# A change to a kernel

A Trainium2 kernel in Tile for eight cores. Each change is traced through the code before it is run; then its result is given, and at the end why.

## The reference

~~~python
import numpy as np
import jax
import jax.numpy as jnp
def _softmax(x, axis=-1):
    return jax.nn.softmax(x, axis=axis)
def _gelu(x):
    return jax.nn.gelu(x, approximate=True)
def _silu(x):
    return jax.nn.silu(x)
def _sigmoid(x):
    return jax.nn.sigmoid(x)
def _layernorm(x, axis=-1, eps=1e-05):
    m = jnp.mean(x, axis=axis, keepdims=True)
    v = jnp.var(x, axis=axis, keepdims=True)
    return (x - m) / jnp.sqrt(v + eps)
def _scatter_add(tgt, idx, src, axis=0):
    return tgt.at[idx].add(src)
def _segment_sum(src, seg, n):
    return jax.ops.segment_sum(src, seg, n)
kernel_name = 'mk_adj_preln_d1_adj_r2_899ddf'
def setup_float32(seed: int=0):
    np.random.seed(seed)
    _w = jnp.asarray
    def _rec_inputs():
        import jax
        import jax.numpy as jnp
        _gk = jax.random.key(0)
        x = 7.22e-05 + 1 * jax.random.normal(jax.random.fold_in(_gk, 1), (4096, 512), jnp.float32)
        _a = jax.random.bernoulli(jax.random.fold_in(_gk, 2), 0.000976562, (4096, 4096))
        _af = _a.astype(jnp.float32)
        adj = _af
        return (x, adj)
    x, adj = _rec_inputs()
    def _L0_gnn_setup():
        import jax, jax.numpy as jnp
        import numpy as np
        N = 4096
        D = 512
        key = jax.random.key(0)
        ks = jax.random.split(key, 13)
        w_scale = 1.0 / np.sqrt(D)
        inp = {'query': jax.random.normal(ks[0], (N, D), dtype=jnp.float32), 'key': jax.random.normal(ks[1], (N, D), dtype=jnp.float32), 'value': jax.random.normal(ks[2], (N, D), dtype=jnp.float32), 'adj_matrix': jax.random.randint(ks[3], (N, N), 0, 2).astype(jnp.float32), 'Wq': jax.random.normal(ks[4], (D, D), dtype=jnp.float32) * w_scale, 'bq': jax.random.normal(ks[5], (D,), dtype=jnp.float32) * 0.01, 'Wk': jax.random.normal(ks[6], (D, D), dtype=jnp.float32) * w_scale, 'bk': jax.random.normal(ks[7], (D,), dtype=jnp.float32) * 0.01, 'Wv': jax.random.normal(ks[8], (D, D), dtype=jnp.float32) * w_scale, 'bv': jax.random.normal(ks[9], (D,), dtype=jnp.float32) * 0.01, 'Wm': jax.random.normal(ks[10], (D, D), dtype=jnp.float32) * w_scale, 'bm': jax.random.normal(ks[11], (D,), dtype=jnp.float32) * 0.01}
        return inp
    _L0_gnn_all = _L0_gnn_setup()
    _L0_gnn_in = {k: v for k, v in _L0_gnn_all.items() if k in ('key', 'value', 'Wq', 'bq', 'Wk', 'bk', 'Wv', 'bv', 'Wm', 'bm')}
    del _L0_gnn_all
    return {'x': x, 'adj': adj, 'L0_gnn_key': _L0_gnn_in['key'], 'L0_gnn_value': _L0_gnn_in['value'], 'L0_gnn_Wq': _L0_gnn_in['Wq'], 'L0_gnn_bq': _L0_gnn_in['bq'], 'L0_gnn_Wk': _L0_gnn_in['Wk'], 'L0_gnn_bk': _L0_gnn_in['bk'], 'L0_gnn_Wv': _L0_gnn_in['Wv'], 'L0_gnn_bv': _L0_gnn_in['bv'], 'L0_gnn_Wm': _L0_gnn_in['Wm'], 'L0_gnn_bm': _L0_gnn_in['bm']}
def reference_float32(x, adj, L0_gnn_key, L0_gnn_value, L0_gnn_Wq, L0_gnn_bq, L0_gnn_Wk, L0_gnn_bk, L0_gnn_Wv, L0_gnn_bv, L0_gnn_Wm, L0_gnn_bm):
    import jax
    import jax.numpy as jnp
    def _L0_gnn_ref(query, key, value, adj_matrix, Wq, bq, Wk, bk, Wv, bv, Wm, bm):
        import jax, jax.numpy as jnp
        import numpy as np
        N = 4096
        D = 512
        q = query @ Wq.T + bq
        k = key @ Wk.T + bk
        v = value @ Wv.T + bv
        scale = q.shape[0] ** 0.5
        scores = jnp.einsum('nd,md->nm', q, k) / scale
        adj_scores = scores * adj_matrix
        adj_scores = jnp.where(jnp.abs(adj_scores) < 1e-05, -1000000000.0, adj_scores)
        prob = jax.nn.softmax(adj_scores, axis=-1)
        x = jnp.einsum('nm,md->nd', prob, v)
        return x @ Wm.T + bm
    h = jnp.maximum(_layernorm(x, axis=-1), 0.0)
    x = x + _L0_gnn_ref(h, L0_gnn_key, L0_gnn_value, adj, L0_gnn_Wq, L0_gnn_bq, L0_gnn_Wk, L0_gnn_bk, L0_gnn_Wv, L0_gnn_bv, L0_gnn_Wm, L0_gnn_bm)
    return x
_drawn_inputs = setup_float32
def setup_float32(seed=0):
    import zlib
    import numpy as np
    out = dict(_drawn_inputs(seed))
    spreads = {}
    factors = {'L0_gnn_bq': 45.838, 'L0_gnn_bk': 64.0, 'L0_gnn_bv': 6.794, 'L0_gnn_bm': 6.348}
    for name, (base, spread) in spreads.items():
        noise = np.random.default_rng([zlib.crc32(name.encode()), seed]).standard_normal(out[name].shape)
        drawn = base * np.exp(spread * noise) if base else spread * noise
        out[name] = jnp.asarray(drawn.astype(out[name].dtype))
    for name, factor in factors.items():
        out[name] = (out[name] * factor).astype(out[name].dtype)
    return out
def setup_inputs():
    return {k: jnp.asarray(v).astype(jnp.bfloat16) for k, v in setup_float32(0).items()}
def reference(**inputs):
    out = reference_float32(**{k: v.astype(jnp.float32) for k, v in inputs.items()})
    return jax.tree.map(lambda v: v.astype(jnp.bfloat16), out)
~~~

## The kernel

This version passes the check below.

~~~python
import concourse.bass as bass
from concourse import mybir
from concourse.masks import make_identity
CORES = ("core_a", "core_b", "hbm")
def input_shard_spec():
    return {"x": (CORES, None), "adj": (CORES, None)}
def kernel(tc, ins, outs):
    nc = tc.nc
    bf = mybir.dt.bfloat16
    f32 = mybir.dt.float32
    ALU = mybir.AluOpType
    ACT = mybir.ActivationFunctionType
    P = 128
    N, D = 4096, 512
    NB = 4
    DC = D // P
    W = 1024
    NJ = N // W
    out = outs[0]
    x, adj = ins["x"], ins["adj"]
    key, value = ins["L0_gnn_key"], ins["L0_gnn_value"]
    Wq, bq = ins["L0_gnn_Wq"], ins["L0_gnn_bq"]
    Wk, bk = ins["L0_gnn_Wk"], ins["L0_gnn_bk"]
    Wv, bv = ins["L0_gnn_Wv"], ins["L0_gnn_bv"]
    Wm, bm = ins["L0_gnn_Wm"], ins["L0_gnn_bm"]
    import contextlib
    with contextlib.ExitStack() as st:
        const = st.enter_context(tc.sbuf_pool(name="const", bufs=1))
        work = st.enter_context(tc.sbuf_pool(name="work", bufs=2))
        zpool = st.enter_context(tc.sbuf_pool(name="zpool", bufs=2))
        ps_s = st.enter_context(tc.psum_pool(name="ps_s", bufs=2))
        ps_u = st.enter_context(tc.psum_pool(name="ps_u", bufs=2))
        ps_m = st.enter_context(tc.psum_pool(name="ps_m", bufs=2))
        x_sb = const.tile([P, NB, D], bf, name="x_sb")
        nc.scalar.dma_start(out=x_sb[:], in_=x[:, :].rearrange("(b p) d -> p b d", p=P))
        WqT = const.tile([P, DC, D], bf, name="WqT", tag="wA")
        nc.sync.dma_start_transpose(out=WqT[:], in_=Wq[:, :])
        Wk_sb = const.tile([P, DC, D], bf, name="Wk_sb", tag="wB")
        nc.scalar.dma_start(out=Wk_sb[:], in_=Wk[:, :].rearrange("(c p) d -> p c d", p=P))
        bq_sb = const.tile([P, DC], bf, name="bq_sb")
        bk_sb = const.tile([P, DC], bf, name="bk_sb")
        bv_sb = const.tile([P, DC], bf, name="bv_sb")
        with nc.allow_non_contiguous_dma(reason="bias columns"):
            nc.gpsimd.dma_start(out=bq_sb[:], in_=bq[:].rearrange("(c p) -> p c", p=P))
            nc.gpsimd.dma_start(out=bk_sb[:], in_=bk[:].rearrange("(c p) -> p c", p=P))
            nc.gpsimd.dma_start(out=bv_sb[:], in_=bv[:].rearrange("(c p) -> p c", p=P))
        keyT = []
        adj_sb = [const.tile([P, N], bf, name=f"adj{b}", tag=f"adj{b}") for b in range(NB)]
        for j in range(NJ):
            kt = const.tile([P, DC, W], bf, name=f"keyT{j}")
            nc.sync.dma_start_transpose(out=kt[:], in_=key[j * W:(j + 1) * W, :])
            keyT.append(kt)
        for b in range(NB):
            nc.gpsimd.dma_start(out=adj_sb[b][:], in_=adj[b * P:(b + 1) * P, :])
        val = []
        for j in range(4):
            vt = const.tile([P, 8, D], bf, name=f"val{j}")
            nc.gpsimd.dma_start(out=vt[:], in_=value[j * 1024:(j + 1) * 1024, :].rearrange("(c p) d -> p c d", p=P))
            val.append(vt)
        bm_bc = const.tile([P, D], bf, name="bm_bc")
        nc.gpsimd.dma_start(out=bm_bc[:], in_=bm[:].partition_broadcast(P))
        ident = const.tile([P, P], bf, name="ident")
        make_identity(nc, ident[:])
        stats = const.tile([P, NB, 6], f32, name="stats")
        mv = const.tile([P, NB, 2], f32, name="mv")
        rstd = const.tile([P, NB], f32, name="rstd")
        nmr = const.tile([P, NB], f32, name="nmr")
        for b in range(NB):
            nc.vector.bn_stats(out=stats[:, b, :], in_=x_sb[:, b, :])
            nc.vector.bn_aggr(out=mv[:, b, :], in_=stats[:, b, :])
        eps = const.tile([P, 1], f32, name="eps")
        nc.vector.memset(eps[:], 1e-5)
        nc.scalar.activation(rstd[:], mv[:, :, 1], ACT.Sqrt, bias=eps[:])
        nc.vector.reciprocal(rstd[:], rstd[:])
        nc.vector.scalar_tensor_tensor(out=nmr[:], in0=mv[:, :, 0], scalar=-1.0, in1=rstd[:], op0=ALU.mult, op1=ALU.mult)
        hT = const.tile([P, DC, D], bf, name="hT", tag="hT")
        for b in range(NB):
            h = work.tile([P, D], bf, name="h")
            nc.scalar.activation(h[:], x_sb[:, b, :], ACT.Relu, bias=nmr[:, b:b + 1], scale=rstd[:, b:b + 1])
            pt = ps_m.tile([P, D], bf, name="pt")
            for c in range(DC):
                nc.tensor.transpose(pt[:, c * P:(c + 1) * P], h[:, c * P:(c + 1) * P], ident[:])
            nc.vector.tensor_copy(hT[:, :, b * P:(b + 1) * P], pt[:].rearrange("p (c n) -> p c n", c=DC))
        qT = const.tile([P, DC, D], bf, name="qT")
        for oc in range(DC):
            pq = ps_u.tile([P, D], f32, name="pu")
            for c in range(DC):
                nc.tensor.matmul(pq[:], WqT[:, c, oc * P:(oc + 1) * P], hT[:, c, :], start=c == 0, stop=c == DC - 1)
            nc.vector.tensor_scalar(qT[:, oc, :], pq[:], bq_sb[:, oc:oc + 1], None, op0=ALU.add)
        qkT = const.tile([P, DC, D], bf, name="qkT")
        for kc in range(DC):
            pq = ps_u.tile([P, D], f32, name="pu")
            for c in range(DC):
                nc.tensor.matmul(pq[:], Wk_sb[:, c, kc * P:(kc + 1) * P], qT[:, c, :], start=c == 0, stop=c == DC - 1)
            nc.vector.tensor_scalar(qkT[:, kc, :], pq[:], 1.0 / 64.0, None, op0=ALU.mult)
        cst = const.tile([P, NB], f32, name="cst")
        pc = ps_m.tile([P, NB], f32, name="pt")
        for b in range(NB):
            for c in range(DC):
                nc.tensor.matmul(pc[:, b:b + 1], qT[:, c, b * P:(b + 1) * P], bk_sb[:, c:c + 1], start=c == 0, stop=c == DC - 1)
        nc.vector.tensor_scalar(cst[:], pc[:], 1.0 / 64.0, None, op0=ALU.mult)
        PT = [None] * NB
        zb = [None] * NB
        mx = const.tile([P, NB, NJ], f32, name="mx")
        nm = const.tile([P, NB], f32, name="nm")
        sm = const.tile([P, NB, NJ], f32, name="sm")
        rinv = const.tile([P, NB], f32, name="rinv")
        def scores(b, j):
            if j == 0:
                zb[b] = zpool.tile([P, N], bf, name="zb", bufs=3)
            ps = ps_s.tile([P, W], f32, name="ps")
            for half in range(W // 512):
                for c in range(DC):
                    nc.tensor.matmul(ps[:, half * 512:(half + 1) * 512], qkT[:, c, b * P:(b + 1) * P],
                                     keyT[j][:, c, half * 512:(half + 1) * 512], start=c == 0, stop=c == DC - 1)
            t = work.tile([P, W], bf, name="t")
            nc.vector.scalar_tensor_tensor(out=t[:], in0=ps[:], scalar=cst[:, b:b + 1], in1=adj_sb[b][:, j * W:(j + 1) * W],
                                           op0=ALU.add, op1=ALU.mult)
            a = work.tile([P, W], bf, name="a")
            nc.scalar.activation(a[:], t[:], ACT.Abs)
            nc.vector.tensor_scalar(a[:], a[:], 1e-5, -1e9, op0=ALU.is_lt, op1=ALU.mult)
            nc.vector.tensor_tensor_reduce(out=zb[b][:, j * W:(j + 1) * W], in0=t[:], in1=a[:], scale=1.0,
                                           scalar=-3e38 if j == 0 else mx[:, b, j - 1:j], op0=ALU.add, op1=ALU.max,
                                           accum_out=mx[:, b, j:j + 1])
        def softmax(b):
            nc.vector.tensor_scalar(nm[:, b:b + 1], mx[:, b, NJ - 1:NJ], -1.0, None, op0=ALU.mult)
            PT[b] = zpool.tile([P, N // P, P], bf, name="PT", bufs=3)
            for j in range(NJ):
                p = work.tile([P, W], bf, name="p")
                nc.scalar.activation(p[:], zb[b][:, j * W:(j + 1) * W], ACT.Exp, bias=nm[:, b:b + 1],
                                     accum_out=sm[:, b, j:j + 1])
                nc.sync.dma_start_transpose(out=PT[b][:, j * 8:(j + 1) * 8, :], in_=p[:])
            nc.vector.reduce_sum(rinv[:, b:b + 1], sm[:, b, :], axis=mybir.AxisListType.X)
            nc.vector.reciprocal(rinv[:, b:b + 1], rinv[:, b:b + 1])
        Wv_sb = const.tile([P, DC, D], bf, name="Wv_sb", tag="wB")
        nc.gpsimd.dma_start(out=Wv_sb[:], in_=Wv[:, :].rearrange("(c p) d -> p c d", p=P))
        WmT = const.tile([P, DC, D], bf, name="WmT", tag="hT")
        nc.sync.dma_start_transpose(out=WmT[:], in_=Wm[:, :])
        B = const.tile([P, DC, D], bf, name="B", tag="wA")
        bv_bc = const.tile([P, DC, P], bf, name="bv_bc")
        def fold_out():
            for ic in range(DC):
                pb = ps_u.tile([P, D], f32, name="pu")
                for c in range(DC):
                    nc.tensor.matmul(pb[:], Wv_sb[:, c, ic * P:(ic + 1) * P], WmT[:, c, :], start=c == 0, stop=c == DC - 1)
                nc.scalar.copy(B[:, ic, :], pb[:])
            pb = ps_u.tile([P, D], f32, name="pu")
            for c in range(DC):
                nc.vector.tensor_copy(bv_bc[:, c, :], bv_sb[:, c:c + 1].to_broadcast([P, P]))
                nc.tensor.matmul(pb[:], bv_bc[:, c, :], WmT[:, c, :], start=c == 0, stop=c == DC - 1)
            brow = const.tile([P, D], f32, name="brow")
            nc.vector.tensor_tensor(out=brow[:], in0=pb[:], in1=bm_bc[:], op=ALU.add)
            for b in range(NB):
                nc.gpsimd.tensor_tensor(out=xb[:, b, :], in0=x_sb[:, b, :], in1=brow[:], op=ALU.add)
        xb = const.tile([P, NB, D], f32, name="xb")
        groups = [list(range(8))]
        def attend(b):
            pu = ps_u.tile([P, D], f32, name="pu")
            for m in range(N // P):
                nc.tensor.matmul(pu[:], PT[b][:, m, :], val[m // 8][:, m % 8, :], start=m == 0, stop=m == N // P - 1)
            u = work.tile([P, D], bf, name="u")
            nc.vector.tensor_scalar(u[:], pu[:], rinv[:, b:b + 1], None, op0=ALU.mult)
            pt = ps_m.tile([P, D], bf, name="pt")
            for c in range(DC):
                nc.tensor.transpose(pt[:, c * P:(c + 1) * P], u[:, c * P:(c + 1) * P], ident[:])
            uT = work.tile([P, D], bf, name="uT")
            nc.vector.tensor_copy(uT[:], pt[:])
            po = ps_m.tile([P, D], f32, name="pt")
            for c in range(DC):
                nc.tensor.matmul(po[:], uT[:, c * P:(c + 1) * P], B[:, c, :], start=c == 0, stop=c == DC - 1)
            mine = work.tile([P, D], bf, name="mine")
            nc.vector.tensor_tensor(out=mine[:], in0=po[:], in1=xb[:, b, :], op=ALU.add)
            every = const.tile([P, 8, D], bf, name=f"every{b}", tag=f"adj{b}")
            with tc.collective(replica_groups=groups, shared_outs=[every[:]], sems=1) as cc:
                (recv,) = cc.sems
                inc = cc.remote_dma_broadcast_einops(every[:], mine[:], remote_sem=recv, repeat="R p f -> S p R f")
                cc.wait_inc(recv, inc, acquire=[every[:]])
            nc.scalar.dma_start(out=out[:, :].rearrange("(r b p) f -> b p r f", r=8, p=P)[b], in_=every[:])
        for j in range(NJ):
            for b in range(2):
                scores(b, j)
        softmax(0)
        softmax(1)
        for j in range(NJ):
            scores(2, j)
        softmax(2)
        fold_out()
        attend(0)
        for j in range(NJ):
            scores(3, j)
        softmax(3)
        attend(1)
        attend(2)
        attend(3)
~~~

## The check

Each version is built for the chip and then run in the instruction-level simulator with its race detector on. The run must end, and the outputs must be finite and agree with the reference within bounds. A version can fail by a data race, a semaphore race, a deadlock, NaN or inf, wrong values, a read of memory that it has not written, or a refusal by the build. The simulator fills memory that was never written with NaN and refuses most reads of bytes that still belong to an earlier tile. Tile gives a tile its slot at its first write; tiles of one tag take their slots in the order in which the code first writes them, while other ready work may be reordered; a deadlock over slots is found when the kernel is built.

## Change 1, to the kernel above

~~~diff
--- before.py
+++ after.py
@@ -1,6 +1,8 @@
+import contextlib
+import ml_dtypes
+import numpy as np
 import concourse.bass as bass
 from concourse import mybir
-from concourse.masks import make_identity
 CORES = ("core_a", "core_b", "hbm")
 def input_shard_spec():
     return {"x": (CORES, None), "adj": (CORES, None)}
@@ -10,12 +12,16 @@
     f32 = mybir.dt.float32
     ALU = mybir.AluOpType
     ACT = mybir.ActivationFunctionType
+    ENG = mybir.EngineType
     P = 128
     N, D = 4096, 512
     NB = 4
     DC = D // P
     W = 1024
     NJ = N // W
+    MC = N // P
+    DOWN, UP = 1e-9, 1e9
+    QS = DOWN / 64.0
     out = outs[0]
     x, adj = ins["x"], ins["adj"]
     key, value = ins["L0_gnn_key"], ins["L0_gnn_value"]
@@ -23,172 +29,228 @@
     Wk, bk = ins["L0_gnn_Wk"], ins["L0_gnn_bk"]
     Wv, bv = ins["L0_gnn_Wv"], ins["L0_gnn_bv"]
     Wm, bm = ins["L0_gnn_Wm"], ins["L0_gnn_bm"]
-    import contextlib
+    eye = nc.inline_tensor(np.eye(P, dtype=ml_dtypes.bfloat16), name="eye")
     with contextlib.ExitStack() as st:
         const = st.enter_context(tc.sbuf_pool(name="const", bufs=1))
         work = st.enter_context(tc.sbuf_pool(name="work", bufs=2))
-        zpool = st.enter_context(tc.sbuf_pool(name="zpool", bufs=2))
+        zpool = st.enter_context(tc.sbuf_pool(name="zpool", bufs=3))
         ps_s = st.enter_context(tc.psum_pool(name="ps_s", bufs=2))
         ps_u = st.enter_context(tc.psum_pool(name="ps_u", bufs=2))
         ps_m = st.enter_context(tc.psum_pool(name="ps_m", bufs=2))
-        x_sb = const.tile([P, NB, D], bf, name="x_sb")
-        nc.scalar.dma_start(out=x_sb[:], in_=x[:, :].rearrange("(b p) d -> p b d", p=P))
-        WqT = const.tile([P, DC, D], bf, name="WqT", tag="wA")
-        nc.sync.dma_start_transpose(out=WqT[:], in_=Wq[:, :])
-        Wk_sb = const.tile([P, DC, D], bf, name="Wk_sb", tag="wB")
-        nc.scalar.dma_start(out=Wk_sb[:], in_=Wk[:, :].rearrange("(c p) d -> p c d", p=P))
-        bq_sb = const.tile([P, DC], bf, name="bq_sb")
-        bk_sb = const.tile([P, DC], bf, name="bk_sb")
-        bv_sb = const.tile([P, DC], bf, name="bv_sb")
+        st.enter_context(tc.manual_schedule(engines={ENG.PE, ENG.SP, ENG.Pool}))
+        def ctile(shape, dt, name, tag=None):
+            return const.tile(shape, dt, name=name, tag=tag or name)
+        x_sb = ctile([P, NB, D], bf, "x_sb")
+        xr = x[:, :].rearrange("(b p) d -> p b d", p=P)
+        Wq_sb = ctile([P, DC, D], bf, "Wq_sb", "wA")
+        Wk_sb = ctile([P, DC, D], bf, "Wk_sb", "wB")
+        Wqr = Wq[:, :].rearrange("(c p) d -> p c d", p=P)
+        Wkr = Wk[:, :].rearrange("(c p) d -> p c d", p=P)
+        nc.sync.dma_start(out=x_sb[:, 0:2, :], in_=xr[:, 0:2, :])
+        nc.scalar.dma_start(out=Wk_sb[:, 0:2, :], in_=Wkr[:, 0:2, :])
+        nc.sync.dma_start(out=Wq_sb[:, 0:2, :], in_=Wqr[:, 0:2, :])
+        nc.scalar.dma_start(out=Wk_sb[:, 2:4, :], in_=Wkr[:, 2:4, :])
+        nc.sync.dma_start(out=Wq_sb[:, 2:4, :], in_=Wqr[:, 2:4, :])
+        nc.sync.dma_start(out=x_sb[:, 2:4, :], in_=xr[:, 2:4, :])
+        ident = ctile([P, P], bf, "ident")
+        nc.gpsimd.dma_start(out=ident[:], in_=eye[:, :])
+        bcol = ctile([P, 3, DC], bf, "bcol")
         with nc.allow_non_contiguous_dma(reason="bias columns"):
-            nc.gpsimd.dma_start(out=bq_sb[:], in_=bq[:].rearrange("(c p) -> p c", p=P))
-            nc.gpsimd.dma_start(out=bk_sb[:], in_=bk[:].rearrange("(c p) -> p c", p=P))
-            nc.gpsimd.dma_start(out=bv_sb[:], in_=bv[:].rearrange("(c p) -> p c", p=P))
-        keyT = []
-        adj_sb = [const.tile([P, N], bf, name=f"adj{b}", tag=f"adj{b}") for b in range(NB)]
+            for i, t in enumerate((bq, bk, bv)):
+                nc.gpsimd.dma_start(out=bcol[:, i, :], in_=t[:].rearrange("(c p) -> p c", p=P))
+        bm_bc = ctile([P, D], bf, "bm_bc")
+        keyT = [ctile([P, DC, 512], bf, f"keyT{j}") for j in range(8)]
+        adj_sb = [ctile([P, N], bf, f"adj{b}") for b in range(NB)]
         for j in range(NJ):
-            kt = const.tile([P, DC, W], bf, name=f"keyT{j}")
-            nc.sync.dma_start_transpose(out=kt[:], in_=key[j * W:(j + 1) * W, :])
-            keyT.append(kt)
-        for b in range(NB):
-            nc.gpsimd.dma_start(out=adj_sb[b][:], in_=adj[b * P:(b + 1) * P, :])
-        val = []
-        for j in range(4):
-            vt = const.tile([P, 8, D], bf, name=f"val{j}")
-            nc.gpsimd.dma_start(out=vt[:], in_=value[j * 1024:(j + 1) * 1024, :].rearrange("(c p) d -> p c d", p=P))
-            val.append(vt)
-        bm_bc = const.tile([P, D], bf, name="bm_bc")
+            for i in (2 * j, 2 * j + 1):
+                nc.sync.dma_start_transpose(out=keyT[i][:], in_=key[i * 512:(i + 1) * 512, :])
+                if i % 2 == 0:
+                    for b in range(3):
+                        nc.sync.dma_start(out=adj_sb[b][:, j * W:(j + 1) * W], in_=adj[b * P:(b + 1) * P, j * W:(j + 1) * W])
+        nc.sync.dma_start(out=adj_sb[3][:], in_=adj[3 * P:4 * P, :])
         nc.gpsimd.dma_start(out=bm_bc[:], in_=bm[:].partition_broadcast(P))
-        ident = const.tile([P, P], bf, name="ident")
-        make_identity(nc, ident[:])
-        stats = const.tile([P, NB, 6], f32, name="stats")
-        mv = const.tile([P, NB, 2], f32, name="mv")
-        rstd = const.tile([P, NB], f32, name="rstd")
-        nmr = const.tile([P, NB], f32, name="nmr")
-        for b in range(NB):
-            nc.vector.bn_stats(out=stats[:, b, :], in_=x_sb[:, b, :])
-            nc.vector.bn_aggr(out=mv[:, b, :], in_=stats[:, b, :])
-        eps = const.tile([P, 1], f32, name="eps")
+        warm = ctile([P, 512], bf, "warm")
+        nc.vector.memset(warm[:], 0.0)
+        for i in range(13):
+            pw = ps_u.tile([P, 512], f32, name="pu")
+            nc.tensor.matmul(pw[:], warm[:, 0:P], warm[:], start=True, stop=True)
+        stats = ctile([P, NB, 6], f32, "stats")
+        mv = ctile([P, NB, 2], f32, "mv")
+        rstd = ctile([P, NB], f32, "rstd")
+        nmr = ctile([P, NB], f32, "nmr")
+        eps = ctile([P, 1], f32, "eps")
         nc.vector.memset(eps[:], 1e-5)
-        nc.scalar.activation(rstd[:], mv[:, :, 1], ACT.Sqrt, bias=eps[:])
-        nc.vector.reciprocal(rstd[:], rstd[:])
-        nc.vector.scalar_tensor_tensor(out=nmr[:], in0=mv[:, :, 0], scalar=-1.0, in1=rstd[:], op0=ALU.mult, op1=ALU.mult)
-        hT = const.tile([P, DC, D], bf, name="hT", tag="hT")
-        for b in range(NB):
-            h = work.tile([P, D], bf, name="h")
-            nc.scalar.activation(h[:], x_sb[:, b, :], ACT.Relu, bias=nmr[:, b:b + 1], scale=rstd[:, b:b + 1])
+        hT = ctile([P, DC, D], bf, "hT", "hT")
+        def norm(h2):
+            bs = slice(2 * h2, 2 * h2 + 2)
+            for b in (2 * h2, 2 * h2 + 1):
+                nc.vector.bn_stats(out=stats[:, b, :], in_=x_sb[:, b, :])
+                nc.vector.bn_aggr(out=mv[:, b, :], in_=stats[:, b, :])
+            nc.scalar.activation(rstd[:, bs], mv[:, bs, 1], ACT.Sqrt, bias=eps[:])
+            nc.vector.reciprocal(rstd[:, bs], rstd[:, bs])
+            nc.vector.scalar_tensor_tensor(out=nmr[:, bs], in0=mv[:, bs, 0], scalar=-1.0, in1=rstd[:, bs],
+                                           op0=ALU.mult, op1=ALU.mult)
+            hs = []
+            for b in (2 * h2, 2 * h2 + 1):
+                h = work.tile([P, D], bf, name="h")
+                nc.scalar.activation(h[:], x_sb[:, b, :], ACT.Relu, bias=nmr[:, b:b + 1], scale=rstd[:, b:b + 1])
+                hs.append(h)
+            return hs
+        def flip(b, h):
             pt = ps_m.tile([P, D], bf, name="pt")
             for c in range(DC):
                 nc.tensor.transpose(pt[:, c * P:(c + 1) * P], h[:, c * P:(c + 1) * P], ident[:])
             nc.vector.tensor_copy(hT[:, :, b * P:(b + 1) * P], pt[:].rearrange("p (c n) -> p c n", c=DC))
-        qT = const.tile([P, DC, D], bf, name="qT")
-        for oc in range(DC):
-            pq = ps_u.tile([P, D], f32, name="pu")
-            for c in range(DC):
-                nc.tensor.matmul(pq[:], WqT[:, c, oc * P:(oc + 1) * P], hT[:, c, :], start=c == 0, stop=c == DC - 1)
-            nc.vector.tensor_scalar(qT[:, oc, :], pq[:], bq_sb[:, oc:oc + 1], None, op0=ALU.add)
-        qkT = const.tile([P, DC, D], bf, name="qkT")
-        for kc in range(DC):
-            pq = ps_u.tile([P, D], f32, name="pu")
-            for c in range(DC):
-                nc.tensor.matmul(pq[:], Wk_sb[:, c, kc * P:(kc + 1) * P], qT[:, c, :], start=c == 0, stop=c == DC - 1)
-            nc.vector.tensor_scalar(qkT[:, kc, :], pq[:], 1.0 / 64.0, None, op0=ALU.mult)
-        cst = const.tile([P, NB], f32, name="cst")
-        pc = ps_m.tile([P, NB], f32, name="pt")
-        for b in range(NB):
-            for c in range(DC):
-                nc.tensor.matmul(pc[:, b:b + 1], qT[:, c, b * P:(b + 1) * P], bk_sb[:, c:c + 1], start=c == 0, stop=c == DC - 1)
-        nc.vector.tensor_scalar(cst[:], pc[:], 1.0 / 64.0, None, op0=ALU.mult)
-        PT = [None] * NB
+        h01 = norm(0)
+        A = ctile([P, DC, D], bf, "A", "A")
+        pa = [ps_s.tile([P, 2, D], f32, name="ps") for _ in range(2)]
+        for c in range(DC):
+            for d in range(DC):
+                nc.tensor.matmul(pa[d // 2][:, d % 2, :], Wq_sb[:, c, d * P:(d + 1) * P], Wk_sb[:, c, :],
+                                 start=c == 0, stop=c == DC - 1)
+        nc.vector.tensor_copy(A[:, 0:2, :], pa[0][:])
+        nc.scalar.copy(A[:, 2:4, :], pa[1][:])
+        bq_bc = ctile([P, DC, P], bf, "bq_bc")
+        nc.vector.tensor_copy(bq_bc[:], bcol[:, 0, :].unsqueeze(2).to_broadcast([P, DC, P]))
+        pc = ps_m.tile([P, 12], f32, name="pt")
+        for d in range(DC):
+            for c in range(DC):
+                nc.tensor.matmul(pc[:, d:d + 1], Wk_sb[:, c, d * P:(d + 1) * P], bcol[:, 0, c:c + 1], start=c == 0, stop=c == DC - 1)
+        for d in range(DC):
+            for c in range(DC):
+                nc.tensor.matmul(pc[:, 4 + d:5 + d], Wq_sb[:, c, d * P:(d + 1) * P], bcol[:, 1, c:c + 1], start=c == 0, stop=c == DC - 1)
+        for c in range(DC):
+            nc.tensor.matmul(pc[:, 8:9], bq_bc[:, c, :], bcol[:, 1, c:c + 1], start=c == 0, stop=c == DC - 1)
+        bqk = ctile([P, 9], f32, "bqk")
+        nc.vector.tensor_copy(bqk[:], pc[:, 0:9])
+        wcol = ctile([P, DC], bf, "wcol")
+        nc.vector.tensor_copy(wcol[:], pc[:, 4:8])
+        qkT = ctile([P, DC, D], bf, "qkT")
+        cst = ctile([P, NB], f32, "cst")
+        def query(h2):
+            ns = slice(h2 * 256, h2 * 256 + 256)
+            for d in range(DC):
+                pq = ps_u.tile([P, 256], f32, name="pu")
+                for c in range(DC):
+                    nc.tensor.matmul(pq[:], A[:, c, d * P:(d + 1) * P], hT[:, c, ns], start=c == 0, stop=c == DC - 1)
+                nc.vector.tensor_scalar(qkT[:, d, ns], pq[:], bqk[:, d:d + 1], QS, op0=ALU.add, op1=ALU.mult)
+            pb = ps_m.tile([P, 2], f32, name="pt")
+            for b in (0, 1):
+                for c in range(DC):
+                    nc.tensor.matmul(pb[:, b:b + 1], hT[:, c, (2 * h2 + b) * P:(2 * h2 + b + 1) * P], wcol[:, c:c + 1],
+                                     start=c == 0, stop=c == DC - 1)
+            nc.vector.tensor_scalar(cst[:, 2 * h2:2 * h2 + 2], pb[:], bqk[:, 8:9], QS, op0=ALU.add, op1=ALU.mult)
         zb = [None] * NB
-        mx = const.tile([P, NB, NJ], f32, name="mx")
-        nm = const.tile([P, NB], f32, name="nm")
-        sm = const.tile([P, NB, NJ], f32, name="sm")
-        rinv = const.tile([P, NB], f32, name="rinv")
+        mx = ctile([P, NB, NJ], f32, "mx")
+        nm = ctile([P, NB], bf, "nm")
+        sm = ctile([P, NB, NJ], f32, "sm")
+        rinv = ctile([P, NB], f32, "rinv")
         def scores(b, j):
             if j == 0:
-                zb[b] = zpool.tile([P, N], bf, name="zb", bufs=3)
+                zb[b] = zpool.tile([P, N], bf, name="zb")
             ps = ps_s.tile([P, W], f32, name="ps")
-            for half in range(W // 512):
+            for half in range(2):
                 for c in range(DC):
                     nc.tensor.matmul(ps[:, half * 512:(half + 1) * 512], qkT[:, c, b * P:(b + 1) * P],
-                                     keyT[j][:, c, half * 512:(half + 1) * 512], start=c == 0, stop=c == DC - 1)
+                                     keyT[2 * j + half][:, c, :], start=c == 0, stop=c == DC - 1)
+            js = slice(j * W, (j + 1) * W)
+            s = work.tile([P, W], bf, name="s")
+            nc.scalar.activation(s[:], ps[:], ACT.Identity, bias=cst[:, b:b + 1])
             t = work.tile([P, W], bf, name="t")
-            nc.vector.scalar_tensor_tensor(out=t[:], in0=ps[:], scalar=cst[:, b:b + 1], in1=adj_sb[b][:, j * W:(j + 1) * W],
-                                           op0=ALU.add, op1=ALU.mult)
-            a = work.tile([P, W], bf, name="a")
-            nc.scalar.activation(a[:], t[:], ACT.Abs)
-            nc.vector.tensor_scalar(a[:], a[:], 1e-5, -1e9, op0=ALU.is_lt, op1=ALU.mult)
-            nc.vector.tensor_tensor_reduce(out=zb[b][:, j * W:(j + 1) * W], in0=t[:], in1=a[:], scale=1.0,
-                                           scalar=-3e38 if j == 0 else mx[:, b, j - 1:j], op0=ALU.add, op1=ALU.max,
-                                           accum_out=mx[:, b, j:j + 1])
+            nc.vector.tensor_tensor(out=t[:], in0=s[:], in1=adj_sb[b][:, js], op=ALU.mult)
+            m = work.tile([P, W], bf, name="m")
+            nc.scalar.activation(m[:], t[:], ACT.Abs)
+            nc.vector.tensor_scalar(m[:], m[:], 1e-5 * DOWN, None, op0=ALU.is_lt)
+            nc.vector.tensor_tensor_reduce(out=zb[b][:, js], in0=t[:], in1=m[:], scale=UP,
+                                           scalar=-3e38 if j == 0 else mx[:, b, j - 1:j],
+                                           op0=ALU.subtract, op1=ALU.max, accum_out=mx[:, b, j:j + 1])
+        PTa = ctile([P, MC, 2 * P], bf, "PTa")
+        PTb = [ctile([P, MC, P], bf, f"PTb{i}") for i in range(2)]
+        probs_T = [PTa[:, :, 0:P], PTa[:, :, P:2 * P], PTb[0][:], PTb[1][:]]
         def softmax(b):
             nc.vector.tensor_scalar(nm[:, b:b + 1], mx[:, b, NJ - 1:NJ], -1.0, None, op0=ALU.mult)
-            PT[b] = zpool.tile([P, N // P, P], bf, name="PT", bufs=3)
             for j in range(NJ):
-                p = work.tile([P, W], bf, name="p")
-                nc.scalar.activation(p[:], zb[b][:, j * W:(j + 1) * W], ACT.Exp, bias=nm[:, b:b + 1],
-                                     accum_out=sm[:, b, j:j + 1])
-                nc.sync.dma_start_transpose(out=PT[b][:, j * 8:(j + 1) * 8, :], in_=p[:])
+                js = slice(j * W, (j + 1) * W)
+                nc.scalar.activation(zb[b][:, js], zb[b][:, js], ACT.Exp, bias=nm[:, b:b + 1], accum_out=sm[:, b, j:j + 1])
+                nc.sync.dma_start_transpose(out=probs_T[b][:, j * 8:(j + 1) * 8, :], in_=zb[b][:, js])
             nc.vector.reduce_sum(rinv[:, b:b + 1], sm[:, b, :], axis=mybir.AxisListType.X)
             nc.vector.reciprocal(rinv[:, b:b + 1], rinv[:, b:b + 1])
-        Wv_sb = const.tile([P, DC, D], bf, name="Wv_sb", tag="wB")
-        nc.gpsimd.dma_start(out=Wv_sb[:], in_=Wv[:, :].rearrange("(c p) d -> p c d", p=P))
-        WmT = const.tile([P, DC, D], bf, name="WmT", tag="hT")
+        flip(0, h01[0])
+        flip(1, h01[1])
+        query(0)
+        h23 = norm(1)
+        scores(0, 0)
+        scores(1, 0)
+        flip(2, h23[0])
+        flip(3, h23[1])
+        query(1)
+        scores(2, 0)
+        for j in range(1, NJ):
+            for b in range(3):
+                scores(b, j)
+        val = [ctile([P, 8, D], bf, f"val{j}") for j in range(4)]
+        def load_val(j):
+            nc.sync.dma_start(out=val[j][:], in_=value[j * 1024:(j + 1) * 1024, :].rearrange("(c p) d -> p c d", p=P))
+        load_val(0)
+        load_val(1)
+        softmax(0)
+        load_val(2)
+        softmax(1)
+        load_val(3)
+        Wv_sb = ctile([P, DC, D], bf, "Wv_sb", "wB")
+        nc.sync.dma_start(out=Wv_sb[:], in_=Wv[:, :].rearrange("(c p) d -> p c d", p=P))
+        WmT = ctile([P, DC, D], bf, "WmT", "hT")
         nc.sync.dma_start_transpose(out=WmT[:], in_=Wm[:, :])
-        B = const.tile([P, DC, D], bf, name="B", tag="wA")
-        bv_bc = const.tile([P, DC, P], bf, name="bv_bc")
+        softmax(2)
+        for j in range(NJ):
+            scores(3, j)
+        softmax(3)
+        B = ctile([P, DC, D], bf, "B", "wA")
+        bv_bc = ctile([P, DC, P], bf, "bv_bc")
+        brow = ctile([P, D], f32, "brow")
+        xb = ctile([P, NB, D], bf, "xb", "A")
         def fold_out():
-            for ic in range(DC):
-                pb = ps_u.tile([P, D], f32, name="pu")
-                for c in range(DC):
-                    nc.tensor.matmul(pb[:], Wv_sb[:, c, ic * P:(ic + 1) * P], WmT[:, c, :], start=c == 0, stop=c == DC - 1)
-                nc.scalar.copy(B[:, ic, :], pb[:])
-            pb = ps_u.tile([P, D], f32, name="pu")
-            for c in range(DC):
-                nc.vector.tensor_copy(bv_bc[:, c, :], bv_sb[:, c:c + 1].to_broadcast([P, P]))
+            for i in range(DC):
+                pb = ps_m.tile([P, D], f32, name="pt")
+                for c in range(DC):
+                    nc.tensor.matmul(pb[:], Wv_sb[:, c, i * P:(i + 1) * P], WmT[:, c, :], start=c == 0, stop=c == DC - 1)
+                nc.scalar.copy(B[:, i, :], pb[:])
+            nc.gpsimd.tensor_copy(bv_bc[:], bcol[:, 2, :].unsqueeze(2).to_broadcast([P, DC, P]))
+            pb = ps_m.tile([P, D], f32, name="pt")
+            for c in range(DC):
                 nc.tensor.matmul(pb[:], bv_bc[:, c, :], WmT[:, c, :], start=c == 0, stop=c == DC - 1)
-            brow = const.tile([P, D], f32, name="brow")
             nc.vector.tensor_tensor(out=brow[:], in0=pb[:], in1=bm_bc[:], op=ALU.add)
             for b in range(NB):
                 nc.gpsimd.tensor_tensor(out=xb[:, b, :], in0=x_sb[:, b, :], in1=brow[:], op=ALU.add)
-        xb = const.tile([P, NB, D], f32, name="xb")
-        groups = [list(range(8))]
-        def attend(b):
-            pu = ps_u.tile([P, D], f32, name="pu")
-            for m in range(N // P):
-                nc.tensor.matmul(pu[:], PT[b][:, m, :], val[m // 8][:, m % 8, :], start=m == 0, stop=m == N // P - 1)
-            u = work.tile([P, D], bf, name="u")
-            nc.vector.tensor_scalar(u[:], pu[:], rinv[:, b:b + 1], None, op0=ALU.mult)
-            pt = ps_m.tile([P, D], bf, name="pt")
-            for c in range(DC):
-                nc.tensor.transpose(pt[:, c * P:(c + 1) * P], u[:, c * P:(c + 1) * P], ident[:])
-            uT = work.tile([P, D], bf, name="uT")
-            nc.vector.tensor_copy(uT[:], pt[:])
+        every = [ctile([P, 8, D], bf, f"every{b}", f"adj{b}") for b in range(NB)]
+        outr = out[:, :].rearrange("(r b p) f -> b p r f", r=8, p=P)
+        def attend(pt, n):
+            uT = work.tile([P, DC, n], bf, name=f"uT{n}")
+            for i in range(DC):
+                pu = ps_u.tile([P, n], f32, name="pu")
+                for m in range(MC):
+                    nc.tensor.matmul(pu[:], val[m // 8][:, m % 8, i * P:(i + 1) * P], pt[:, m, :],
+                                     start=m == 0, stop=m == MC - 1)
+                nc.vector.tensor_copy(uT[:, i, :], pu[:])
+            return uT
+        def rows(b, uT, n0):
             po = ps_m.tile([P, D], f32, name="pt")
             for c in range(DC):
-                nc.tensor.matmul(po[:], uT[:, c * P:(c + 1) * P], B[:, c, :], start=c == 0, stop=c == DC - 1)
+                nc.tensor.matmul(po[:], uT[:, c, n0:n0 + P], B[:, c, :], start=c == 0, stop=c == DC - 1)
             mine = work.tile([P, D], bf, name="mine")
-            nc.vector.tensor_tensor(out=mine[:], in0=po[:], in1=xb[:, b, :], op=ALU.add)
-            every = const.tile([P, 8, D], bf, name=f"every{b}", tag=f"adj{b}")
-            with tc.collective(replica_groups=groups, shared_outs=[every[:]], sems=1) as cc:
-                (recv,) = cc.sems
-                inc = cc.remote_dma_broadcast_einops(every[:], mine[:], remote_sem=recv, repeat="R p f -> S p R f")
-                cc.wait_inc(recv, inc, acquire=[every[:]])
-            nc.scalar.dma_start(out=out[:, :].rearrange("(r b p) f -> b p r f", r=8, p=P)[b], in_=every[:])
-        for j in range(NJ):
-            for b in range(2):
-                scores(b, j)
-        softmax(0)
-        softmax(1)
-        for j in range(NJ):
-            scores(2, j)
-        softmax(2)
+            nc.vector.scalar_tensor_tensor(out=mine[:], in0=po[:], scalar=rinv[:, b:b + 1], in1=xb[:, b, :],
+                                           op0=ALU.mult, op1=ALU.add)
+            return mine
         fold_out()
-        attend(0)
-        for j in range(NJ):
-            scores(3, j)
-        softmax(3)
-        attend(1)
-        attend(2)
-        attend(3)
+        with tc.collective(replica_groups=[list(range(8))], shared_outs=[e[:] for e in every], sems=NB) as cc:
+            def send(b, mine):
+                inc = cc.remote_dma_broadcast_einops(every[b][:], mine[:], remote_sem=cc.sems[b], repeat="R p f -> S p R f")
+                cc.wait_inc(cc.sems[b], inc, acquire=[every[b][:]])
+                nc.sync.dma_start(out=outr[b], in_=every[b][:])
+            uT = attend(PTa[:], 2 * P)
+            m0 = rows(0, uT, 0)
+            m1 = rows(1, uT, P)
+            send(0, m0)
+            send(1, m1)
+            send(2, rows(2, attend(PTb[0][:], P), 0))
+            send(3, rows(3, attend(PTb[1][:], P), 0))
~~~

### Trace

**Step 1. The diff in order.**
- Header: `make_identity` gives way to an inline `eye`; new constants include `DOWN`, `UP` and `QS`.
- Pools: `zpool` gets `bufs=3`; PE, SP and Pool come under `tc.manual_schedule`.
- Loads: split x, Wq and Wk DMAs; Wq is no longer transposed; `bcol` [P,3,4]; eight `keyT` of 512 rows; adj in pieces.
- Thirteen warm-up matmuls under tag `pu`.
- `norm`/`flip` by halves; `A` = Wq^T Wk in `ps_s`; bias products in `pc`; `query`.
- `scores` rescaled by 1e-9; `nm` is bf16; Exp in place in `zb`; `PTa`/`PTb` replace PT.
- Tail: `attend` yields transposed results, `rows` normalises, one collective carries four semaphores. Tag reuse: wA (Wq_sb, B), wB (Wk_sb, Wv_sb), hT (hT, WmT), A (A, xb), adj{b} (adj, every).

**Step 2. Is SBUF space enough?** Bytes per partition, small tiles padded to 32:
- x_sb, wA, wB, hT, A and qkT: 6 × 4096 = 24576.
- keyT 32768, adj 32768, val 32768, PTa 16384, PTb 16384: 131072, giving 155648.
- ident 256, bm_bc, warm, bq_bc and bv_bc 4 × 1024, brow 2048: 6400, giving 162048.
- Small tiles: about 576, giving 162624.
- work: h 1024, s, t and m 2048 each, uT256 2048, uT128 1024, mine 1024 = 11264, times 2 = 22528, giving 185152.
- zpool: 3 × 8192 = 24576, giving 209728.

The Trainium skill's SBUF page gives about 208 KiB usable, about 212,800 bytes, so about 3,100 remain. The bf16 `xb` is 4096 bytes and needs no larger slot than A. `ps_s` holds 2 × 2 banks, `ps_u` 2 and `ps_m` 2: eight.

**Step 3. Do the accumulation groups clear each other?** For A, `for c` is outside `for d`, so four groups are open together. `pa[d // 2][:, d % 2, :]` is 512 fp32, exactly one bank each; d=0,1 use two banks of pa[0], d=2,3 two of pa[1]. The skill's PSUM page says a starting matmul clears bits only over its own bank, so the groups stay separate. In `pc`, groups share one bank, but each column finishes c=0..3 before the next starts; clearing touches bits, not data. Columns 9 to 11 are never written, and the reads stop at `pc[:, 0:9]`.

**Step 4. Does the new algebra match?** `Wq_sb` has the output index on partitions, so A[d,e] = sum_o Wq[o,d] Wk[o,e]. `query` forms sum_d A[d,e] h[n,d], adds `bqk[:, d]` = Wk^T bq, and scales. `wcol` = Wq^T bk, multiplied by hT, gives h Wq^T bk per row; `bqk[:, 8:9]` is bq·bk on every partition through `bq_bc`. All four terms of q·k are present, each times 1e-9/64. Query half 1 covers columns 256 to 511 and cst 2:4, matching blocks 2 and 3.

**Step 5. Does the 1e-9 scaling survive?** Scores near 1 become about 1e-9, and the threshold 1e-14; both are far above the smallest normal of bf16 or fp32. `m` is 1 when masked. The final line is `op0=ALU.subtract` with `scale=UP`. If scale follows op0, unmasked gives t·1e9 and masked gives (0−1)·1e9 = −1e9. If scale fell on in0 before op0, masked would be −1 and the values wrong. The old `scale=1.0` cannot tell, and the Trainium skill does not say. The name order and the constants fit the first reading; this stays a risk.

**Step 6. Rows without any neighbour.** At density about 0.001, some of 4096 rows are empty. Then mx is fp32 −1e9 while zb holds bf16(−1e9); an fp32 bias would leave a gap of many thousands and make Exp overflow or vanish. `nm = ctile([P, NB], bf, "nm")` rounds the same number the same way, so zb + nm = 0 and Exp gives 1 throughout. For ordinary rows the rounding of nm cancels between the weights and `sm`. Whether ScalarE takes a bf16 bias pointer is not stated by the skill, though its tables page allows bf16 operands generally.

**Step 7. Transposes and in-place Exp.** `zb[b][:, js]` is read and written at identical addresses by one activation, then transposed by SP. For b=0 the destination is `PTa[:, j*8:(j+1)*8, 0:P]`: middle step 512 bytes, runs of 256 bytes, 32-byte aligned, 2-byte dtype. All transposes issue from SP, so there is one stream. b=1 fills the other half before `attend(PTa)` reads 256 columns.

**Step 8. Can the fixed orders form a cycle?** PE runs warm, A, pc, flip(0), flip(1), query(0), scores(0,0), scores(1,0), flip(2), flip(3), query(1), scores, scores(3), fold_out, attend. h23 needs h01's slots, freed by flips ahead of it. SP order: the Wv load needs Wk's readers, finished in pc; the WmT transpose needs hT's readers, finished in query(1); neither follows a later SP instruction. zb[3] takes zb[0]'s slot after softmax(0)'s transposes, which stand on SP before softmax(2). pu, pt and ps are evacuated by DVE or ACT, whose work does not depend on later PE instructions. The warm tiles have no reader and release after their matmul. No cycle appears.

**Step 9. The tail.** uT[:, i, n] = sum over keys of value × exp; key m·128+p matches both `val[m // 8][:, m % 8]` and PT column m. `rows` multiplies by B = Wv^T Wm^T, then by `rinv` per row and adds xb. brow carries Wm bv + bm, valid since the weights sum to one. Pool's xb adds touch SBUF only; `pb` goes through DVE, so Pool avoids PSUM.

**Step 10. The collective.** `every{b}` takes adj's slot; the last reader of adj3 is scores(3,3), earlier than the collective. Each send has its own `cc.sems[b]` and its own buffer, so no increment of another send can meet its wait. All cores send in order 0,1,2,3. `mine` has two slots: the third write waits for send 0, which needs nothing later. The output DMA reads `every[b]` after `acquire=[every[b][:]]`.

**Step 11. Weighing.** No certain fault was found. What remains uncertain is the place of `scale` (F), the bf16 bias (H), the strided transpose and the small SBUF margin (H). The riskiest new access is the remote write into `every[b]` over adj's bytes, closed by `shared_outs=[e[:] for e in every]` together with the tag release. The forecast is that this version passes.

Verdict before the run: it passes the check (chance of passing: 75 in 100).

### Result

The version passed the check.

## Why change 1 passed

A near version produced NaN or inf:

~~~text
concourse.bass_interp.WorkerFailure: Worker process crashed during simulation: 1 (exit code 1), 2 (exit code 1), 3 (exit code 1), 4 (exit code 1), 5 (exit code 1), 6 (exit code 1), 7 (exit code 1), 8 (exit code 1)
Worker 1 raised bass_rust.NonfiniteError: dt.bfloat16@zb_340_set:[[4096, 128], [1, 1024]]_acted has 5120 nonfinite elements, 3.90625%
(The other workers' errors are in this exception's `raised`, and on stderr.)
~~~

From that version to this one:

~~~diff
--- before.py
+++ after.py
@@ -143,5 +143,5 @@
         zb = [None] * NB
         mx = ctile([P, NB, NJ], f32, "mx")
-        nm = ctile([P, NB], f32, "nm")
+        nm = ctile([P, NB], bf, "nm")
         sm = ctile([P, NB, NJ], f32, "sm")
         rinv = ctile([P, NB], f32, "rinv")
~~~

The weakest place is a row whose 4096 adjacencies are all 0. There `t` is 0, `m` is 1, and `scale=UP` with `op0=ALU.subtract` gives -1e9. The maximum goes to fp32 `mx` unrounded, but `zb` is bf16: near 1e9 its step is 2^22 = 4194304, so it stores -998244352. The softmax bias must carry the same rounding. `nm = ctile([P, NB], bf, "nm")` gives +998244352, the sum is 0 and Exp gives 1 in every column, the uniform row the reference also has.

With the near version's fp32 `nm` the sum is 1000000000 - 998244352 = 1755648, and Exp overflows. Its message names `zb` after the activation, [128 × 1024], with 5120 nonfinite elements: 5 × 1024, or 5/128 = 3.90625%, whole rows, likely five without a neighbour in that block.

The passing kernel kept fp32 `nm` safely because bf16 `a` held the -1e9 mask already rounded before the reduce, so `mx` and `zb` agreed. Change 1 moved the 1e9 inside the reduce and thus needs the bf16 bias. The rule is rounding arithmetic read from the dtypes in the code; the message confirms it.

On a chip. No chip run of this version is shown, and a pass in the simulator leaves that open.

The trace in hindsight. The forecast was right. Step 6 decided it: it names the rows without neighbours, the fp32/bf16 gap and the line that closes it; the gap is 1755648, so Exp overflows.

Step 11 is false in "riskiest new access is the remote write into `every[b]`": the passing kernel already places `every` on tag `adj{b}` and broadcasts into it with `shared_outs=[every[:]]`. The riskiest new point was the bias dtype, which step 11 lists only as a legality doubt.

Step 5 rested on a guess about where `scale` acts. The near run fits scaling after the subtraction, since a masked value of -1 would not overflow. The pass also settles, for the build and simulator, that the bf16 bias, the strided transpose and the SBUF total are accepted.

To carry over. When a change moves a huge mask constant from a bf16 tile into an fp32 reduce whose elementwise output is bf16 and whose maximum is fp32, check that the softmax bias is rounded as the stored scores are, taking a fully masked row as the test case.
